# A change to a kernel

A Trainium2 kernel in raw Bass. Each change is traced through the code before it is run; then its result is given, and at the end why.

## The inputs

From the reference program:

~~~python
kernel_name = 'mk_metaformer_d4_conv_nchw256_r4_7619d2'
~~~

The reference program's inputs, by name, type and shape:

~~~text
x: float32 [16, 64, 24, 24]
L0_conv_w1: float32 [8, 64]
L0_conv_b1: float32 [8]
L0_conv_w2: float32 [64, 8]
L0_conv_b2: float32 [64]
L0_ffn_gate_w: float32 [64, 8]
L0_ffn_gate_b: float32 [8]
L0_ffn_W1: float32 [8, 64, 128]
L0_ffn_b1: float32 [8, 128]
L0_ffn_W2: float32 [8, 128, 64]
L0_ffn_b2: float32 [8, 64]
L1_conv_w1: float32 [8, 64]
L1_conv_b1: float32 [8]
L1_conv_w2: float32 [2, 128, 8]
L1_conv_b2: float32 [2, 128]
L1_ffn_Wr: float32 [64, 8]
L1_ffn_br: float32 [8]
L1_ffn_ln_g: float32 [8, 64]
L1_ffn_ln_b: float32 [8, 64]
L1_ffn_W1: float32 [8, 64, 256]
L1_ffn_b1: float32 [8, 256]
L1_ffn_W2: float32 [8, 256, 64]
L1_ffn_b2: float32 [8, 64]
L2_conv_w1: float32 [32, 64]
L2_conv_w2: float32 [64, 32]
L2_conv_w_enc: float32 [1, 64]
L2_conv_b_enc: float32 [1]
L2_ffn_router_w: float32 [8, 64]
L2_ffn_w1: float32 [8, 682, 64]
L2_ffn_w2: float32 [8, 64, 682]
L2_ffn_w3: float32 [8, 682, 64]
L3_conv_weight: float32 [64, 1, 3, 3]
L3_conv_bias: float32 [64]
L3_ffn_router_w: float32 [8, 64]
L3_ffn_w1: float32 [8, 682, 64]
L3_ffn_w2: float32 [8, 64, 682]
L3_ffn_w3: float32 [8, 682, 64]
~~~

## The kernel

This version passes the check below. Parts that the changes do not touch are left out, as marked.

~~~python
import numpy as np
import concourse.bass as bass
from concourse import mybir
from contextlib import ExitStack
FP32 = mybir.dt.float32
FP16 = mybir.dt.float16
I32 = mybir.dt.int32
ALU = mybir.AluOpType
ACT = mybir.ActivationFunctionType
AX = mybir.AxisListType
ds = bass.ds
B, C, HW = 16, 64, 24
PIX = HW * HW
P = 128
HALVES = 2
HB = B // HALVES
QS = HB // 2
NTOK = HB * PIX
NT = NTOK // P
QT = NT // 2
E, TOPK = 8, 2
ROWS = 256
SUB = ROWS // P
# ... lines 24 to 29 left out
WSCALE = 16.0
RW = 2 * C + 2
# ... lines 32 to 40 stand in the diff
BIG = 1e30
_K = {}
# ... lines 43 to 47 left out
KCOLS = _at
def constants():
    k = np.zeros((P, KCOLS), np.float32)
    p = np.arange(P)
    def put(name, a):
        k[:, _K[name][0]:_K[name][0] + _K[name][1]] = np.asarray(a, np.float32).reshape(-1, _K[name][1])
    put("ident", np.eye(P))
    put("tri", p[:, None] < p[None, :])
    put("blk", (p[:, None] // C) == (p[None, :] // C))
    put("i2", (p[:, None] % C) == np.arange(C)[None, :])
    tok = np.arange(QT)[None, :] * P + p[:, None]
    s, pix = tok // PIX, tok % PIX
    r, c = (pix // HW) % 2, pix % 2
    sr, sc = 2 * r - 1, 2 * c - 1
    sign = np.stack([np.ones_like(r), sc, sr, sr * sc], -1)
    own = s[:, :, None] == np.arange(QS)
    put("haar", own[:, :, :, None] * sign[:, :, None, :])
    put("ind", own)
    put("mask", np.stack([p < P // 2, p >= P // 2], -1))
    put("e8", (E - np.arange(E))[None])
    put("k4", (4 - np.arange(4))[None])
    put("tile", np.arange(TILES + WORD - UNROLL)[None] - 1)
    put("thr", (np.arange(MAXE) * ROWS)[None])
    return k
_S = {}
_at = 0
for _n, _w in (("c0w1", 16), ("c0w2", P), ("c0b1", 1), ("c0b2", 1), ("c1w1", 16), ("c1w2", 4 * P), ("c1b1", 1),
               ("c1b2", 4), ("c2w1", C), ("c2w2", P), ("c2we", 1), ("c2be", 1), ("c3w", 9), ("c3b", 1),
               ("r0", 16), ("r1", 16), ("r2", 16), ("r3", 16), ("rb0", E), ("rb1", E)):
# ... lines 77 to 89 stand in the diff
            return ctx.enter_context(nc.sbuf_tensor(name, shape, dt))
        def sem(name):
# ... lines 92 to 94 left out
        K = sb("K", [P, KCOLS])
        S = sb("S", [P, SCOLS])
        x = [sb(f"x{h}", [P, NT, C]) for h in range(HALVES)]
        xn = sb("xn", [P, NT, C])
        tmp = sb("tmp", [P, NT, C])
        rowsb = [sb(f"rowsb{h}", [P, NT, RW], FP16) for h in range(HALVES)]
        w01 = sb("w01", [P, 2 * E * (H0 + H1)], FP16)
# ... lines 102 to 117 stand in the diff
        wencb = sb("wencb", [P, P])
        st = sb("st", [P, 8, NT])
        lg, eq, k1, k2 = (sb(n, [P, NT, E]) for n in ("lg", "eq", "k1", "k2"))
# ... lines 121 to 145 left out
        act = [sb(f"act{i}", [P, 2 * ROWS]) for i in range(2)]
        hb = [sb(f"hb{i}", [P, 2 * ROWS]) for i in range(2)]
# ... lines 148 to 154 stand in the diff
        PW = HW + 2
        pad = w01[:, 0:2 * QS * PW * PW].bitcast(FP32).rearrange("p (s a b) -> p s a b", s=QS, a=PW)
        PB = [ctx.enter_context(nc.psum_tensor(f"bank{i}", [P, 512], FP32)) for i in range(8)]
        def kc(name, rows=P):
            return K[0:rows, _K[name][0]:_K[name][0] + _K[name][1]]
        def sc(name, p0=0, p1=P):
            return S[p0:p1, _S[name][0]:_S[name][0] + _S[name][1]]
# ... lines 162 to 185 stand in the diff
        def n_of(l, h):
            return l * HALVES + h
        def group_base(l, h):
            return sum(G[a] * TILES for a, b in order[:n_of(l, h)])
        def tile_base(l, h):
            return n_of(l, h) * TILES
# ... lines 192 to 212 left out
        def pair(t, j):
            return t[:, 2 * j:2 * j + 2, :].rearrange("p q c -> p (q c)")
# ... lines 215 to 218 left out
        def gain_view(v):
            m, k = divmod(v, 3)
            t0 = 9 * m + (0, 4, 5)[k]
# ... lines 222 to 303 stand in the diff
                ahead = AHEAD if l < 2 else 2
                def load(t, i, k):
                    r = (k + t) % UNROLL
                    wait_from(sp, s["xT_done"], i * UNROLL + (tb + k + t - UNROLL + 1))
                    sp.dma_start(xs[r][:, :].bitcast(I32), rows_d[h][ds((i * UNROLL + (k + t)) * ROWS, ROWS), :].rearrange(
                        "(p s) c -> p (s c)", s=SUB)).then_inc(xs_ld[r], 16)
                def store(i, k):
                    sp.wait_ge(s["y_done"], i * UNROLL + (tb + k + 1))
                    sp.dma_start(y_d[h][ds((i * UNROLL + k) * ROWS, ROWS), :].rearrange(
                        "(p s) c -> p (s c)", s=SUB), ysb[k][:, :]).then_inc(y_st[k], 16)
                sp.wait_ge(s["first_sent"], 16 * NT * (n + 1))
                sp.wait_ge(s["second_sent"], 16 * NT * (n + 1))
# ... lines 316 to 330 left out
                body(LOOPS - 2, last=True)
                for k in range(UNROLL + 1):
# ... lines 333 to 360 stand in the diff
                for a in range(0, per, NT * RW // 2):
                    w = min(NT * RW // 2, per - a)
                    pool.dma_start(flat[:, a:a + w], words(0)[:, 0:w]).then_inc(s["table_zero"], 16)
            pool.wait_ge(s["table_zero"], 16 * NZERO)
            def scatter(l, h):
# ... lines 366 to 370 left out
                pool.wait_ge(s["first_sent"], 16 * NT * (n + 1))
# ... lines 372 to 394 left out
        def _(a):
            turn = Turn()
            def ln():
                for t0, t1 in PARTS:
                    a.wait_ge(s["centred"], turn(s["centred"]))
                    a.activation(tmp[:, t0:t1, :], xn[:, t0:t1, :], ACT.Square).then_inc(s["squared"], 1)
                a.wait_ge(s["var_ready"], turn(s["var_ready"]))
                a.activation(st[:, 3, :], st[:, 2, :], ACT.Sqrt).then_inc(s["std_ready"], 1)
# ... lines 403 to 413 left out
            def conv(l):
# ... lines 415 to 418 left out
                elif l == 1:
                    a.wait_ge(s["hid_ps"], turn(s["hid_ps"]))
                    a.activation(mid[0:16, :], PB[4][0:16, 0:QS], ACT.Relu, bias=sc("c1b1")[0:16, :]).then_inc(s["hid_ready"], 1)
                    a.wait_ge(s["out4_ps"], turn(s["out4_ps"]))
                    for k in range(4):
                        ins = a.activation(par[:, k, :], PB[5][:, k * QS:(k + 1) * QS], ACT.Sigmoid,
                                           bias=sc("c1b2")[:, k:k + 1])
                    ins.then_inc(s["out4_ready"], 1)
                elif l == 2:
                    a.wait_ge(s["z_ps"], turn(s["z_ps"]))
                    a.activation(sm[:, 16:32], PB[1][:, 0:16], ACT.Sigmoid, bias=sc("c2be")).then_inc(s["z_ready"], 1)
                    gate_tail(C, None, None, None)
# ... lines 431 to 437 stand in the diff
                    a.wait_ge(s["xn_ready"], 2 * NP * n_of(l, h) + NP + p + 1)
# ... lines 439 to 456 stand in the diff
                def body(i):
                    es = experts(a, h, i, range(UNROLL))
                    for k in range(UNROLL):
# ... lines 460 to 463 left out
                        for c in range(chunks):
                            o = slice(c * ROWS, (c + 1) * ROWS)
                            b1 = b1T[l][:, ds(es[k] * chunks + c, 1)]
                            for dst in (hid[k % 2], hid_hl[k]):
                                ins = a.activation(dst[:, o], PB[k][:, o], ACT.Gelu, scale=1.0 / WSCALE, bias=b1)
                        ins.then_inc(s["gelu_ready"], 1)
# ... lines 470 to 472 left out
            def moe23(l, h):
# ... lines 474 to 490 left out
                def take(i, k, t):
                    r = (k + t) % UNROLL
                    a.wait_ge(s["xT_ps"], i * UNROLL + (tb + k + t + 1))
                    a.wait_ge(s["y_done"], i * UNROLL + (tb + k + t - UNROLL + 1))
# ... lines 495 to 507 left out
                take(0, 1, 0)
                body(0)
# ... lines 510 to 539 stand in the diff
            def link(ins):
                ins.then_inc(s["dve_chain"], 1)
                v.wait_ge(s["dve_chain"], turn(s["dve_chain"]))
            def bc(ap, m):
                return ap.unsqueeze(2).broadcast_to([ap.shape[0], ap.shape[1], m])
            def bt(ap, m):
# ... lines 546 to 552 stand in the diff
                    v.tensor_tensor(xn[:, t0:t1, :], xh[:, t0:t1, :], bc(st[:, 1, t0:t1], C), ALU.subtract
                                    ).then_inc(s["centred"], 1)
                for t0, t1 in PARTS:
                    v.wait_ge(s["squared"], turn(s["squared"]))
                    ins = v.tensor_reduce(st[:, 0, t0:t1], tmp[:, t0:t1, :], AX.X, ALU.add)
                link(ins)
                v.tensor_scalar(st[:, 2, :], st[:, 0, :], 1.0 / C, eps, ALU.mult, ALU.add).then_inc(s["var_ready"], 1)
                v.wait_ge(s["std_ready"], turn(s["std_ready"]))
                link(v.reciprocal(st[:, 4, :], st[:, 3, :]))
                link(v.tensor_tensor(st[:, 5, :], st[:, 4, :], st[:, 4, :], ALU.mult))
                link(v.tensor_tensor(st[:, 5, :], st[:, 5, :], st[:, 2, :], ALU.mult))
                link(v.tensor_scalar(st[:, 5, :], st[:, 5, :], -0.5, 1.5, ALU.mult, ALU.add))
                link(v.tensor_tensor(st[:, 4, :], st[:, 4, :], st[:, 5, :], ALU.mult))
                for t0, t1 in PARTS:
                    v.tensor_tensor(xn[:, t0:t1, :], xn[:, t0:t1, :], bc(st[:, 4, t0:t1], C), ALU.mult
                                    ).then_inc(s["xn_ready"], 1)
                v.wait_ge(s["xn_ready"], turn(s["xn_ready"], NP))
            def gained(dst, src, kind, op):
                for k in range(NV):
                    if k % 3 == 0:
                        v.wait_ge(s["gain_ps"], turn(s["gain_ps"]))
                    t0, t1 = gain_view(k)
# ... lines 575 to 663 left out
            def tr_out(dst_flat):
                for b, (j0, j1) in enumerate(TB):
                    v.wait_ge(s["t_ps"], turn(s["t_ps"]))
                    v.tensor_copy(dst_flat[:, j0 * P:j1 * P], PB[b][:, 0:(j1 - j0) * P]).then_inc(s["t_done"], 1)
# ... lines 668 to 682 left out
                            ins = v.tensor_scalar(img[:, smp], win, w, sc("c3b"), ALU.mult, ALU.add)
# ... lines 684 to 700 left out
            def route(l, h):
# ... lines 702 to 760 left out
                v.wait_ge(s["pos_ready"], n_of(l, h) + 1)
# ... lines 762 to 765 left out
                link(v.tensor_copy(eidw, eidr[:, WORD - 1::UNROLL]))
                for k in reversed(range(WORD - 1)):
# ... lines 768 to 800 stand in the diff
                    t = i * UNROLL + (tb + k)
                    v.wait_ge(s["y_grp"], i * (UNROLL * G[l]) + (gb + (k + 1) * G[l]))
                    wait_from(v, y_st[k], i * 16 + 16 * LOOPS * n)
                    wait_from(v, s["y_done"], t - 1)
                    y = yb[k % 2][:, :].rearrange("p (u c) -> p u c", u=SUB)
                    if l < 2:
                        src = PB[4 + k % 2][:, 0:SUB * C].rearrange("p (u c) -> p u c", u=SUB)
                        ins = v.tensor_tensor(y, src, bt(b2R[l][:, ds(e * C, C)], SUB), ALU.add)
                    else:
# ... lines 810 to 816 stand in the diff
                    r = (k + t) % UNROLL
                    v.wait_ge(s["xT_ps"], i * UNROLL + (tb + k + t + 1))
                    gv = xs[r][:, :].bitcast(FP32).rearrange("p (s c) -> p s c", s=SUB)[:, :, RW // 2 - 1]
                    if t == UNROLL - 1:
                        wait_from(v, s["y_done"], i * UNROLL + (tb + k))
                    v.tensor_scalar(gt[r][:, :], gv, 1.0 / WSCALE, None, ALU.mult)
                    v.tensor_copy(xT[r][:, :], PB[6 + r % 2][:, :].bitcast(FP16)[:, 0:ROWS]).then_inc(s["xT_done"], 1)
                def split(i, k):
                    v.wait_ge(s["gelu_ready"], i * UNROLL + (gb + k + 1))
                    w = (l + 1) * ROWS
                    p = hid_hl[k]
                    v.tensor_tensor(p[:, 2 * ROWS:2 * ROWS + w], hid[k % 2][:, 0:w], p[:, 0:w], ALU.subtract
                                    ).then_inc(s["hp_ready"], 1)
# ... lines 830 to 846 left out
                    v.tensor_tensor(p, PB[2 + q % 2][0:CH, :], p, ALU.mult).then_inc(s["prod_ready"], 1)
# ... lines 848 to 867 left out
                else:
                    body23(0, first=True)
                    middle(v, body23)
                    body23(LOOPS - 1)
# ... lines 872 to 911 stand in the diff
                for h in range(HALVES):
# ... lines 913 to 915 left out
                if l == 3:
                    wprep()
                for h in range(HALVES):
# ... lines 919 to 927 stand in the diff
            def wait_part(n, norm, j):
# ... lines 929 to 941 stand in the diff
            def conv0(n):
                pe.wait_ge(s["mixed_ready"], turn(s["mixed_ready"]))
                for smp in range(HB):
# ... lines 945 to 978 left out
                for s4 in range(QS):
                    for q in range(2):
                        r = slice(q * C, (q + 1) * C)
# ... lines 982 to 988 stand in the diff
                pe.matmul(PB[4][0:hr, 0:QS], sc(f"{c}w1"), sm[:, 20:24], start=True, stop=True).then_inc(s["hid_ps"], 1)
                pe.wait_ge(s["hid_ready"], turn(s["hid_ready"]))
            def spread(src, kind):
                for k in range(NV):
                    m, part = divmod(k, 3)
                    if part == 1:
                        at = (kind * QS + 2 * m) * C
# ... lines 996 to 1027 left out
            def conv3(n):
# ... lines 1029 to 1031 left out
                flat = tmp[:, :, :].rearrange("p t c -> p (t c)")
                transposes(lambda j: flat[:, j * P:(j + 1) * P], s["res_ps"])
            def route(l, h):
                pe.wait_ge(s["applied"], n_of(l, h) + 1)
                transposes(lambda j: pair(xn, j), s["t_ps"], n_of(l, h), 1)
                flat = tmp[:, :, :].rearrange("p t c -> p (t c)")
                for b, (j0, j1) in enumerate(TB):
                    pe.wait_ge(s["t_done"], turn(s["t_done"]))
# ... lines 1040 to 1045 left out
                pe.matmul(PB[7][:, 0:E * NT], one16[:, :], mt[:, :], start=True, stop=True).then_inc(s["rank_ps"], 1)
            def prep(l, h):
                n = n_of(l, h)
                if n > 0:
                    pe.wait_ge(s["route_ready"], n)
                if l == 0:
# ... lines 1052 to 1088 stand in the diff
                g0 = group_base(2, 0)
                width = (H0, H1)[l] if l < 2 else 0
# ... lines 1091 to 1099 left out
                def up01(i, k, t, e):
                    r = (k + t) % UNROLL
                    pe.wait_ge(s["xT_done"], i * UNROLL + (tb + k + t + 1))
                    for c in range(l + 1):
                        o = slice(c * ROWS, (c + 1) * ROWS)
                        at = ds(e * width + c * P, P)
# ... lines 1106 to 1178 left out
                pe.wait_ge(s["route_ready"], 2 * (l + 1))
# ... lines 1180 to 1188 left out
                else:
                    turn_rows(0, 0, 0)
                    turn_rows(0, 1, 0)
                    body23(0, first=True)
# ... lines 1193 to 1206 stand in the diff
                        ins = pe.matmul(PB[6][:, 2 * e + c:2 * e + c + 1], stage[1][0:C, at:at + P], lnT[0:C, E + e:E + e + 1],
# ... lines 1208 to 1257 stand in the diff
~~~

## The check

Each version is built for the chip and then run in the instruction-level simulator with its race detector on. The run must end, and the outputs must be finite and agree with the reference within bounds. A version can fail by a data race, a semaphore race, a deadlock, NaN or inf, wrong values, a read of memory that it has not written, or a refusal by the build. The simulator fills memory that was never written with NaN and refuses most reads of bytes that still belong to an earlier tile.

## Change 1, to the kernel above

~~~diff
--- before.py
+++ after.py
@@ -32,9 +32,9 @@
 H0, H1, H2 = 128, 256, 682
 CH = 114
 NCH = 6
-CH_AT = [c * CH for c in range(NCH - 1)] + [H2 - CH]
-OVERLAP = NCH * CH - H2
+HP = NCH * CH
 SPLIT = 2
+NSP, NFU = 2 * SPLIT, NCH - 2 * SPLIT
 TBANK = 4
 TB = [(b * TBANK, min(QT, (b + 1) * TBANK)) for b in range(-(-QT // TBANK))]
 EPS_C, EPS_T = 1e-6, 1e-5
@@ -77,13 +77,72 @@
     _S[_n] = (_at, _w)
     _at += _w
 SCOLS = _at
+def token_major(x):
+    a = x.reshape(HALVES, 2, QS, C, PIX).transpose(0, 2, 4, 1, 3).reshape(HALVES, QT, P, 2 * C)
+    return np.ascontiguousarray(a.transpose(0, 2, 1, 3).reshape(HALVES, P, NT * C))
+def image_major(t):
+    a = t.reshape(HALVES, P, QT, 2, C).transpose(0, 2, 1, 3, 4).reshape(HALVES, QS, PIX, 2, C)
+    return np.ascontiguousarray(a.transpose(0, 3, 1, 4, 2).reshape(B, C, HW, HW))
+def small_table(w):
+    t = np.zeros((P, SCOLS), np.float32)
+    def put(name, rows, cols, a):
+        at = _S[name][0]
+        t[rows, at + cols.start:at + cols.stop] = a
+    for q in range(2):
+        cq, hq, zq = slice(q * C, (q + 1) * C), slice(q * 8, (q + 1) * 8), slice(q * 32, (q + 1) * 32)
+        one = slice(0, 1)
+        put("c0w1", cq, hq, w["L0_conv_w1"].T)
+        put("c0w2", hq, cq, w["L0_conv_w2"].T)
+        put("c0b1", hq, one, w["L0_conv_b1"][:, None])
+        put("c0b2", cq, one, w["L0_conv_b2"][:, None])
+        put("c1w1", cq, hq, w["L1_conv_w1"].T)
+        put("c1b1", hq, one, w["L1_conv_b1"][:, None])
+        put("c1b2", cq, slice(0, 4), w["L1_conv_b2"].reshape(2, C, 2).transpose(1, 0, 2).reshape(C, 4))
+        for k in range(2):
+            for i in range(2):
+                at = (2 * k + i) * P + q * C
+                put("c1w2", hq, slice(at, at + C), w["L1_conv_w2"][k].reshape(C, 2, 8)[:, i, :].T)
+        put("c2w1", cq, zq, w["L2_conv_w1"].T)
+        put("c2w2", zq, cq, w["L2_conv_w2"].T)
+        put("c2we", cq, one, w["L2_conv_w_enc"].T)
+        put("c3w", cq, slice(0, 9), w["L3_conv_weight"].reshape(C, 9))
+        put("c3b", cq, one, w["L3_conv_bias"][:, None])
+        put("r0", cq, hq, w["L0_ffn_gate_w"])
+        put("r1", cq, hq, w["L1_ffn_Wr"])
+        put("r2", cq, hq, w["L2_ffn_router_w"].T)
+        put("r3", cq, hq, w["L3_ffn_router_w"].T)
+    every = slice(0, P)
+    put("c2be", every, slice(0, 1), w["L2_conv_b_enc"][None, :])
+    put("rb0", every, slice(0, E), w["L0_ffn_gate_b"][None, :])
+    put("rb1", every, slice(0, E), w["L1_ffn_br"][None, :])
+    return t
+def bias_table(w):
+    ln = [np.concatenate([w[f"L1_ffn_ln_{n}"].T] * 2, 0) for n in ("g", "b")]
+    b1 = [w["L0_ffn_b1"].T, w["L1_ffn_b1"].reshape(2 * E, P).T]
+    b2 = [np.broadcast_to(w[f"L{l}_ffn_b2"].reshape(1, E * C), (P, E * C)) for l in (0, 1)]
+    return np.ascontiguousarray(np.concatenate(b1 + ln + b2, 1))
+def narrow_experts(w, l):
+    up = np.concatenate([w[f"L{l}_ffn_W1"].transpose(1, 0, 2).reshape(C, -1)] * 2, 0)
+    w2 = w[f"L{l}_ffn_W2"].reshape(E, -1, P, C).transpose(2, 0, 1, 3).reshape(P, -1)
+    return np.ascontiguousarray(np.concatenate([up, w2], 1))
+def wide_experts(w, l):
+    pad = HP - H2
+    ups = []
+    for n in ("w1", "w3"):
+        u = np.pad(w[f"L{l}_ffn_{n}"], ((0, 0), (0, pad), (0, 0))).transpose(2, 0, 1).reshape(C, E * HP)
+        ups.append(np.concatenate([u, u], 0))
+    d = np.pad(w[f"L{l}_ffn_w2"], ((0, 0), (0, 0), (0, pad))).transpose(2, 0, 1).reshape(NCH, CH, E, C)
+    split = d[:NSP].transpose(1, 2, 0, 3).reshape(CH, E * NSP * C)
+    plain = d[NSP:].transpose(1, 2, 0, 3).reshape(CH, E * NFU * C)
+    return (np.ascontiguousarray(np.concatenate(ups, 1)),
+            np.ascontiguousarray(np.concatenate([split, plain], 1)))
 class Turn:
     def __init__(self):
         self.n = {}
     def __call__(self, sem, by=1):
         self.n[id(sem)] = self.n.get(id(sem), 0) + by
         return self.n[id(sem)]
-def program(nc, I, konst, out):
+def program(nc, I, out):
     ctx = ExitStack()
     with ctx:
         def sb(name, shape, dt=FP32):
@@ -102,16 +161,16 @@
         wA = {0: w01[:, 0:E * H0], 1: w01[:, 2 * E * H0:2 * E * H0 + E * H1]}
         wB = {0: w01[:, E * H0:2 * E * H0], 1: w01[:, 2 * E * H0 + E * H1:]}
         wD = {0: sb("w0d", [P, E * 2 * C], FP16), 1: sb("w1d", [P, E * 4 * C], FP16)}
-        b1T = {0: sb("b1T0", [P, E]), 1: sb("b1T1", [P, 2 * E])}
-        b2R = {0: sb("b2R0", [P, E * C]), 1: sb("b2R1", [P, E * C])}
+        bias = sb("bias_sb", [P, 5 * E + 2 * E * C])
+        b1T = {0: bias[:, 0:E], 1: bias[:, E:3 * E]}
+        lnT = bias[:, 3 * E:5 * E]
+        b2R = {l: bias[:, 5 * E + l * E * C:5 * E + (l + 1) * E * C] for l in (0, 1)}
         gA, gB = sb("gA", [P, E * NCH * CH], FP16), sb("gB", [P, E * NCH * CH], FP16)
         uA, uB = sb("uA", [P, E * NCH * CH], FP16), sb("uB", [P, E * NCH * CH], FP16)
-        NSP, NFU = 2 * SPLIT, NCH - 2 * SPLIT
         dW = sb("dW", [CH, E * NSP * 2 * C], FP16)
         dV = dW[:, :].rearrange("p (k s c) -> p k s c", s=2, c=C)
         dF = sb("dF", [CH, E * NFU * C])
-        stage = [sb(f"stage{i}", [P, E * NCH * C]) for i in range(2)]
-        lnT = sb("lnT", [P, 2 * E])
+        stage = [sb(f"stage{i}", [P, E * (H1 + 2 * C)]) for i in range(2)]
         id16, tri16, one16 = (sb(n, [P, P], FP16) for n in ("id16", "tri16", "one16"))
         onef = sb("onef", [P, 2])
         i15 = sb("i15", [P, C])
@@ -148,7 +207,9 @@
         prod = act + hb
         hl = [sb(f"hl{i}", [P, 4 * ROWS], FP16) for i in range(SPLIT)]
         hid = hb
-        w2_in = {0: stage[0][:, E * H0:E * (H0 + C)], 1: stage[0][:, E * (H0 + C):E * (H0 + 3 * C)]}
+        NARROW = {0: E * (H0 + C), 1: E * (H1 + 2 * C)}
+        up_in = {0: stage[0][:, 0:E * H0], 1: stage[1][:, 0:E * H1]}
+        w2_in = {0: stage[0][:, E * H0:NARROW[0]], 1: stage[1][:, E * H1:NARROW[1]]}
         hid_hl = [t[:, :] for t in hl] + [t[:, :].bitcast(FP16) for t in act]
         yb = [sb(f"yb{i}", [P, SUB * C]) for i in range(2)]
         ysb = [sb(f"ysb{i}", [P, SUB * C]) for i in range(UNROLL)]
@@ -162,24 +223,21 @@
         ident = kc("ident")
         PARTS = [(0, 4 * TBANK), (4 * TBANK, NT)]
         NP = len(PARTS)
-        names = ("const_ld small_ld zeroed rows_zero x_ld0 x_ld1 dve_chain consts_done xin_ps xin_done centred squared "
+        names = ("const_ld small_ld rows_zero x_ld0 x_ld1 dve_chain consts_done centred squared "
                  "var_ready std_ready xn_ready mixed_ready sums_ps rows_ready cov_ps diag_ready tr_ps normv_ready "
                  "norm_root ns_ready ns_ps col_ps v_ready hid_ps hid_ready gate_ps gate_ready gain_ps applied "
                  "pool_ps out4_ps out4_ready gate_wide par_ready band_ps band_ready z_ps z_ready t_ps t_done "
                  "split_hi logits_ps logit_shift exp_ready onehot_ready rank_ps pos_ready route_ready first_sent second_gate second_sent "
                  "first_added xT_ps xT_done h_ps s_ready hp_ready y_grp y_done "
-                 "stage_ld0 stage_ld1 stage_used wt_ps w_hi w_lo gelu_ready prod_ready hi_ready conv_done res_ps stored "
-                 "b_ld b_ps b_done l1b_ps w01_done table_zero").split()
+                 "stage_ld0 stage_ld1 stage_used w_hi w_lo gelu_ready prod_ready hi_ready conv_done res_ps stored "
+                 "bias_ld b_done l1b_ps w01_done table_zero").split()
         s = {n: sem(n) for n in names}
         xs_ld = [sem(f"xs_ld{i}") for i in range(UNROLL)]
         second_added = [sem(f"second_added{p}") for p in range(NP)]
         y_st = [sem(f"y_st{i}") for i in range(UNROLL)]
         block = ctx.enter_context(nc.Block())
         NL = 4
-        WT_BANKS = 30
-        def wt_after(k):
-            return 6 * (k + 1) if 0 <= k < 4 else 24 + 3 * (k - 3) if k >= 4 else 3 * (k + 1)
-        SMALL = 16 * (2 * 20 + 3)
+        PIECES, UPW = 5, E // 2 * HP
         NZERO = HALVES * -(-(TILES * ROWS // P * RW) // (NT * RW))
         G = [1, 1, 3, 3]
         order = [(l, h) for l in range(NL) for h in range(HALVES)]
@@ -222,82 +280,27 @@
             return t0, t0 + (4, 1, 4)[k]
         NV = 6
         GAIN_BANKS = [(6, 7), (0, 1), (2, 3), (4, 5)]
-        def small_weights():
-            small, later = [], []
-            for q in range(2):
-                cq, hq = slice(q * C, (q + 1) * C), slice(q * 8, (q + 1) * 8)
-                small += [
-                    (sc("c0w1")[cq, hq], I["L0_conv_w1"].rearrange("o c -> c o")),
-                    (sc("c0w2")[hq, cq], I["L0_conv_w2"].rearrange("c o -> o c")),
-                    (sc("c0b1")[hq, :], I["L0_conv_b1"].rearrange("(c o) -> c o", o=1)),
-                    (sc("c0b2")[cq, :], I["L0_conv_b2"].rearrange("(c o) -> c o", o=1)),
-                    (sc("r0")[cq, hq], I["L0_ffn_gate_w"]),
-                ]
-                later += [
-                    (sc("c1w1")[cq, hq], I["L1_conv_w1"].rearrange("o c -> c o")),
-                    (sc("c1b1")[hq, :], I["L1_conv_b1"].rearrange("(c o) -> c o", o=1)),
-                    (sc("c1b2")[cq, :].rearrange("p (k t) -> p k t", k=2), I["L1_conv_b2"].rearrange("k (c t) -> c k t", t=2)),
-                    (sc("c2w1")[cq, q * 32:(q + 1) * 32], I["L2_conv_w1"].rearrange("o c -> c o")),
-                    (sc("c2w2")[q * 32:(q + 1) * 32, cq], I["L2_conv_w2"].rearrange("c o -> o c")),
-                    (sc("c2we")[cq, :], I["L2_conv_w_enc"].rearrange("o c -> c o")),
-                    (sc("c3w")[cq, :], I["L3_conv_weight"].rearrange("c o a b -> c (o a b)")),
-                    (sc("c3b")[cq, :], I["L3_conv_bias"].rearrange("(c o) -> c o", o=1)),
-                    (sc("r1")[cq, hq], I["L1_ffn_Wr"]),
-                    (sc("r2")[cq, hq], I["L2_ffn_router_w"].rearrange("e c -> c e")),
-                    (sc("r3")[cq, hq], I["L3_ffn_router_w"].rearrange("e c -> c e")),
-                ]
-                for k in range(2):
-                    for t in range(2):
-                        v = sc("c1w2")[hq, (2 * k + t) * P + q * C:(2 * k + t) * P + (q + 1) * C]
-                        later.append((v, I["L1_conv_w2"][k].rearrange("(c t) h -> t h c", t=2)[t]))
-            small.append((sc("rb0"), I["L0_ffn_gate_b"].partition_broadcast(P)))
-            later.append((sc("c2be"), I["L2_conv_b_enc"].partition_broadcast(P)))
-            later.append((sc("rb1"), I["L1_ffn_br"].partition_broadcast(P)))
-            return small, later
         @block.sync
         def _(sp):
             turn = Turn()
-            sp.dma_start(K[:, :], konst).then_inc(s["const_ld"], 16)
-            for h in range(HALVES):
-                for q in range(2):
-                    b0 = h * HB + q * QS
-                    dst = (xn, tmp)[h][q * C:(q + 1) * C, :, :].rearrange("p t c -> p (t c)").rearrange(
-                        "p (s n) -> p s n", s=QS)
-                    sp.dma_start(dst, I["x"][b0:b0 + QS].rearrange("s c a b -> c s (a b)")).then_inc(s[f"x_ld{h}"], 16)
+            sp.dma_start(x[0][:, :, :].rearrange("p t c -> p (t c)"), I["tokens"][0]).then_inc(s["x_ld0"], 16)
+            sp.dma_start(K[:, :], I["konst"]).then_inc(s["const_ld"], 16)
+            sp.dma_start(S[:, :], I["small"]).then_inc(s["small_ld"], 16)
+            sp.dma_start(x[1][:, :, :].rearrange("p t c -> p (t c)"), I["tokens"][1]).then_inc(s["x_ld1"], 16)
+            sp.dma_start(bias[:, :], I["bias"]).then_inc(s["bias_ld"], 16)
             for l in (0, 1):
-                sp.dma_start(w2_in[l].rearrange("p (e k c) -> p e k c", e=E, c=C),
-                             I[f"L{l}_ffn_W2"].rearrange("e (k p) c -> p e k c", p=P)).then_inc(s["b_ld"], 16)
-                sp.dma_start(b2R[l][:, :], I[f"L{l}_ffn_b2"].rearrange("e c -> (e c)").partition_broadcast(P)
-                             ).then_inc(s["b_ld"], 16)
-            sp.dma_start(act[0][0:E, 0:P], I["L0_ffn_b1"]).then_inc(s["b_ld"], 16)
-            sp.dma_start(act[1][0:2 * E, 0:P], I["L1_ffn_b1"].rearrange("e (k p) -> (e k) p", p=P)).then_inc(s["b_ld"], 16)
-            for d in range(2):
-                sp.dma_start(act[0][0:E, P + d * C:P + (d + 1) * C], I["L1_ffn_ln_g"]).then_inc(s["b_ld"], 16)
-                sp.dma_start(act[1][0:E, P + d * C:P + (d + 1) * C], I["L1_ffn_ln_b"]).then_inc(s["b_ld"], 16)
-            for l, w in ((0, H0), (1, H1)):
-                for d in range(2):
-                    sp.dma_start(stage[l][d * C:(d + 1) * C, 0:E * w].rearrange("p (e n) -> p e n", e=E),
-                                 I[f"L{l}_ffn_W1"].rearrange("e d n -> d e n")).then_inc(s[f"stage_ld{l}"], 16)
+                sp.dma_start(stage[l][:, 0:NARROW[l]], I[f"narrow{l}"]).then_inc(s[f"stage_ld{l}"], 16)
             def load_stage(l, pieces):
                 for k in pieces:
                     if l == 2 and k < 2:
-                        sp.wait_ge(s["stage_used"], 2)
+                        sp.wait_ge(s["stage_used"], k + 1)
                     else:
-                        sp.wait_ge(s["wt_ps"], (l - 2) * WT_BANKS + wt_after(k - 2))
+                        sp.wait_ge(s["w_lo"], (l - 2) * PIECES + max(k - 1, 0))
                     if k < 4:
-                        w = I[f"L{l}_ffn_{('w1', 'w3')[k // 2]}"][4 * (k % 2):4 * (k % 2 + 1)]
-                        v = stage[k % 2][0:CH, :].rearrange("p (k e d c) -> p k e d c", k=NCH, e=4, d=2)
-                        for c in range(NCH):
-                            for d in range(2):
-                                sp.dma_start(v[:, c, :, d, :], w[:, CH_AT[c]:CH_AT[c] + CH, :].rearrange("e p c -> p e c")
-                                             ).then_inc(s[f"stage_ld{k % 2}"], 16)
+                        dst, src = stage[k % 2][:, 0:UPW], I[f"up{l}"][:, k * UPW:(k + 1) * UPW]
                     else:
-                        w = I[f"L{l}_ffn_w2"][4 * (k - 4):4 * (k - 3)]
-                        sp.dma_start(stage[k % 2][0:C, 0:4 * H2].rearrange("p (e n) -> p e n", e=4),
-                                     w.rearrange("e c n -> c e n")).then_inc(s[f"stage_ld{k % 2}"], 16)
-            sp.wait_ge(s["zeroed"], 1)
-            for dst, src in small_weights()[1]:
-                sp.dma_start(dst, src, allow_slow_non_contiguous=True).then_inc(s["small_ld"], 16)
+                        dst, src = stage[k % 2][0:CH, 0:E * NCH * C], I[f"down{l}"]
+                    sp.dma_start(dst, src).then_inc(s[f"stage_ld{k % 2}"], 16)
             load_stage(2, range(2))
             def moe(l, h):
                 n, tb = n_of(l, h), tile_base(l, h)
@@ -333,28 +336,25 @@
                     store(*divmod((LOOPS - 1) * UNROLL - 1 + k, UNROLL))
             for l in range(NL):
                 if l == 3:
-                    load_stage(3, range(2, 6))
+                    load_stage(3, range(1, 5))
                 for h in range(HALVES):
                     moe(l, h)
                 if l == 0:
-                    load_stage(2, range(2, 6))
-                    load_stage(3, range(2))
+                    load_stage(2, range(2, 5))
+                    load_stage(3, range(1))
             for h in range(HALVES):
-                for q in range(2):
-                    b0 = h * HB + q * QS
-                    sp.wait_ge(s["t_done"], (NL * HALVES + HALVES + h + 1) * len(TB))
-                    src = (xn, tmp)[h][q * C:(q + 1) * C, :, :].rearrange("p t c -> p (t c)").rearrange(
-                        "p (s n) -> p s n", s=QS)
-                    sp.dma_start(out[b0:b0 + QS].rearrange("s c a b -> c s (a b)"), src).then_inc(s["stored"], 16)
-            sp.wait_ge(s["stored"], 16 * 2 * HALVES)
+                for p, (t0, t1) in enumerate(PARTS):
+                    sp.wait_ge(second_added[p], 16 * (t1 - t0) * (n_of(NL - 1, h) + 1))
+                    sp.dma_start(out[h].rearrange("p (t c) -> p t c", c=C)[:, t0:t1, :], x[h][:, t0:t1, :]
+                                 ).then_inc(s["stored"], 16)
+            sp.wait_ge(s["stored"], 16 * NP * HALVES)
         @block.gpsimd
         def _(pool):
-            pool.memset(S[:, :], 0.0).then_inc(s["zeroed"], 1)
             pool.memset(rowsb[0][:, :, :], 0.0).then_inc(s["rows_zero"], 1)
             pool.memset(onef[:, :], 1.0).then_inc(s["rows_zero"], 1)
             pool.wait_ge(s["rows_zero"], 2)
             for h in range(HALVES):
-                pool.wait_ge(s[f"x_ld{h}"], 32)
+                pool.wait_ge(s[f"x_ld{h}"], 16)
             for h in range(HALVES):
                 flat = rows_d[h].rearrange("(p r) c -> p (r c)", p=P)
                 per = TILES * ROWS // P * (RW // 2)
@@ -431,7 +431,7 @@
             def prep(l, h):
                 ln()
                 if n_of(l, h) == 0:
-                    a.wait_ge(s["small_ld"], SMALL)
+                    a.wait_ge(s["small_ld"], 16)
                 conv(l)
                 ln()
                 for p, (t0, t1) in enumerate(PARTS):
@@ -439,18 +439,18 @@
                     a.activation(rowsb[h][:, t0:t1, 0:C], xn[:, t0:t1, :], ACT.Copy).then_inc(s["split_hi"], 1)
                 a.wait_ge(s["logit_shift"], turn(s["logit_shift"]))
                 a.activation(ex[:, :], ex[:, :], ACT.Exp).then_inc(s["exp_ready"], 1)
-            def wprep():
-                for k in range(2):
-                    for b in range(12):
-                        a.wait_ge(s["wt_ps"], turn(s["wt_ps"]))
-                        dst = (gA, uA)[k][:, b * 4 * CH:(b + 1) * 4 * CH]
-                        a.activation(dst, PB[b % 4][:, 0:4 * CH], ACT.Copy, scale=WSCALE).then_inc(s["w_hi"], 1)
-                for k in range(2):
-                    for b in range(2):
-                        a.wait_ge(s["wt_ps"], turn(s["wt_ps"]))
-                        a.activation(dV[:, (2 * k + b) * 8:(2 * k + b + 1) * 8, 0, :], PB[4 + (3 * k + b) % 2][0:CH, :].rearrange(
-                            "p (k c) -> p k c", c=C), ACT.Copy, scale=WSCALE).then_inc(s["w_hi"], 1)
-                    turn(s["wt_ps"])
+            def wprep(l):
+                if l == 3:
+                    a.wait_ge(s["y_done"], tile_base(3, 0))
+                for k in range(PIECES):
+                    a.wait_ge(s[f"stage_ld{k % 2}"], 16 * turn(s[f"stage_ld{k % 2}"]))
+                    if k < 4:
+                        dst = (gA, uA)[k // 2][:, k % 2 * UPW:(k % 2 + 1) * UPW]
+                        src = stage[k % 2][:, 0:UPW]
+                    else:
+                        dst = dV[:, :, 0, :]
+                        src = stage[0][0:CH, 0:E * NSP * C].rearrange("p (k c) -> p k c", c=C)
+                    a.activation(dst, src, ACT.Copy, scale=WSCALE).then_inc(s["w_hi"], 1)
             def moe01(l, h):
                 gb = group_base(l, h)
                 chunks = l + 1
@@ -510,30 +510,26 @@
                 middle(a, body)
                 body(LOOPS - 1, last=True)
             def first_weights():
-                for l, w in ((0, H0), (1, H1)):
+                for l in (0, 1):
                     if l == 0:
-                        a.wait_ge(s["stage_ld0"], 32)
+                        a.wait_ge(s["stage_ld0"], 16 * turn(s["stage_ld0"]))
                     else:
                         a.wait_ge(s["w01_done"], 1)
-                    a.activation(wA[l][:, :], stage[l][:, 0:E * w], ACT.Copy, scale=WSCALE).then_inc(s["w_hi"], 1)
-                a.wait_ge(s["b_ld"], 16 * 10)
-                for l in (0, 1):
+                        turn(s["stage_ld1"])
+                    a.activation(wA[l][:, :], up_in[l], ACT.Copy, scale=WSCALE)
                     a.activation(wD[l][:, :].rearrange("p (k s c) -> p k s c", s=2, c=C)[:, :, 0, :],
                                  w2_in[l].rearrange("p (k c) -> p k c", c=C), ACT.Copy, scale=WSCALE).then_inc(s["w_hi"], 1)
-            a.wait_ge(s["zeroed"], 1)
-            for dst, src in small_weights()[0]:
-                a.dma_start(dst, src, allow_slow_non_contiguous=True).then_inc(s["small_ld"], 16)
             for l in range(NL):
                 for h in range(HALVES):
                     prep(l, h)
                     if l == 0 and h == 0:
                         first_weights()
                 if l == 3:
-                    wprep()
+                    wprep(l)
                 for h in range(HALVES):
                     (moe01 if l < 2 else moe23)(l, h)
                 if l == 0:
-                    wprep()
+                    wprep(2)
         @block.vector
         def _(v):
             turn = Turn()
@@ -546,7 +542,9 @@
                 return ap.unsqueeze(1).broadcast_to([ap.shape[0], m, ap.shape[1]])
             def ln(xh, eps, added=None):
                 for p, (t0, t1) in enumerate(PARTS):
-                    if added is not None:
+                    if isinstance(added, str):
+                        v.wait_ge(s[added], 16)
+                    elif added is not None:
                         v.wait_ge(second_added[p], 16 * (t1 - t0) * (added + 1))
                     link(v.tensor_reduce(st[:, 0, t0:t1], xh[:, t0:t1, :], AX.X, ALU.add))
                     link(v.tensor_scalar(st[:, 1, t0:t1], st[:, 0, t0:t1], 1.0 / C, None, ALU.mult))
@@ -768,33 +766,25 @@
                     link(v.scalar_tensor_tensor(eidw, eidw, float(E), eidr[:, k:k + TILES - UNROLL + 1:UNROLL], ALU.mult, ALU.add))
                 v.tensor_copy(eid[h][:, :], eidw).then_inc(s["route_ready"], 1)
             def prep(l, h):
-                ln(x[h], EPS_C, n_of(l - 1, h) if l > 0 else None)
+                ln(x[h], EPS_C, n_of(l - 1, h) if l > 0 else f"x_ld{h}")
                 (conv0, conv1, conv2, conv3)[l](x[h], h)
                 if n_of(l, h) == 0:
                     v.wait_ge(s["table_zero"], 16 * NZERO)
                 ln(x[h], EPS_T)
                 route(l, h)
             def wprep():
-                for k in range(2):
-                    for b in range(12):
-                        v.wait_ge(s["w_hi"], turn(s["w_hi"]))
-                        hi = (gA, uA)[k][:, b * 4 * CH:(b + 1) * 4 * CH]
-                        lo = (gB, uB)[k][:, b * 4 * CH:(b + 1) * 4 * CH]
-                        v.scalar_tensor_tensor(lo, PB[b % 4][:, 0:4 * CH], WSCALE, hi, ALU.mult, ALU.subtract
+                for k in range(PIECES):
+                    v.wait_ge(s["w_hi"], turn(s["w_hi"]))
+                    if k < 4:
+                        hi, lo = ((gA, gB), (uA, uB))[k // 2]
+                        at = slice(k % 2 * UPW, (k % 2 + 1) * UPW)
+                        v.scalar_tensor_tensor(lo[:, at], stage[k % 2][:, 0:UPW], WSCALE, hi[:, at], ALU.mult, ALU.subtract
                                                ).then_inc(s["w_lo"], 1)
-                for k in range(2):
-                    for b in range(2):
-                        v.wait_ge(s["w_hi"], turn(s["w_hi"]))
-                        at = slice((2 * k + b) * 8, (2 * k + b + 1) * 8)
-                        v.scalar_tensor_tensor(dV[:, at, 1, :], PB[4 + (3 * k + b) % 2][0:CH, :].rearrange(
-                            "p (k c) -> p k c", c=C), WSCALE, dV[:, at, 0, :], ALU.mult, ALU.subtract).then_inc(s["w_lo"], 1)
-                    v.wait_ge(s["wt_ps"], turn(s["wt_ps"], 27 if k == 0 else 3))
-                    v.tensor_scalar(dF[:, k * 512:(k + 1) * 512], PB[4 + (3 * k + 2) % 2][0:CH, :], WSCALE, None, ALU.mult
-                                    ).then_inc(s["w_lo"], 1)
-                v.wait_ge(s["w_lo"], turn(s["w_lo"], 30))
-                last = dF[0:OVERLAP, :].rearrange("p (e k c) -> p e k c", e=E, k=NFU)[:, :, NFU - 1, :]
-                v.memset(last, 0.0).then_inc(s["w_lo"], 1)
-                turn(s["w_lo"])
+                    else:
+                        src = stage[0][0:CH, 0:E * NSP * C].rearrange("p (k c) -> p k c", c=C)
+                        v.scalar_tensor_tensor(dV[:, :, 1, :], src, WSCALE, dV[:, :, 0, :], ALU.mult, ALU.subtract)
+                        v.tensor_scalar(dF[:, :], stage[0][0:CH, E * NSP * C:E * NCH * C], WSCALE, None, ALU.mult
+                                        ).then_inc(s["w_lo"], 1)
             def moe(l, h):
                 n, tb, gb = n_of(l, h), tile_base(l, h), group_base(l, h)
                 def evict(i, k, e=None):
@@ -810,7 +800,7 @@
                         src = PB[4 + k % 2][:, 0:SUB * 2 * C].rearrange("p (u s c) -> p u c s", u=SUB, s=2)
                         ins = v.tensor_reduce(y, src, AX.X, ALU.add)
                     ins.then_inc(s["b_done"], 1)
-                    v.wait_ge(s["b_done"], t + 4)
+                    v.wait_ge(s["b_done"], t + 2)
                     v.tensor_tensor(ysb[k][:, :].rearrange("p (u c) -> p u c", u=SUB), y, bc(gt[k][:, :], C), ALU.mult
                                     ).then_inc(s["y_done"], 1)
                 def take(i, k, t):
@@ -872,40 +862,26 @@
                     evict(LOOPS - 1, UNROLL - 2)
                     evict(LOOPS - 1, UNROLL - 1)
             def first_weights():
-                v.wait_ge(s["b_ps"], 1)
-                v.tensor_copy(b1T[0][:, :], PB[5][:, 0:E])
-                link(v.tensor_copy(b1T[1][:, :], PB[5][:, 64:64 + 2 * E]))
-                v.tensor_copy(lnT[:, :], PB[5][:, 128:128 + 2 * E]).then_inc(s["b_done"], 1)
-                v.wait_ge(s["b_done"], 1)
                 v.wait_ge(s["l1b_ps"], 1)
-                v.tensor_tensor(b1T[1][:, :], b1T[1][:, :], PB[6][:, 0:2 * E], ALU.add).then_inc(s["b_done"], 1)
+                v.tensor_tensor(b1T[1], b1T[1], PB[6][:, 0:2 * E], ALU.add)
                 for e in range(E):
                     ins = v.tensor_scalar(stage[1][:, e * H1:(e + 1) * H1], stage[1][:, e * H1:(e + 1) * H1], lnT[:, e:e + 1],
                                           None, ALU.mult)
                 ins.then_inc(s["w01_done"], 1)
-                for l, w in ((0, H0), (1, H1)):
-                    v.wait_ge(s["w_hi"], turn(s["w_hi"]))
-                    link(v.scalar_tensor_tensor(wB[l][:, :], stage[l][:, 0:E * w], WSCALE, wA[l][:, :], ALU.mult, ALU.subtract))
-                v.wait_ge(s["b_ld"], 16 * 10)
                 for l in (0, 1):
                     v.wait_ge(s["w_hi"], turn(s["w_hi"]))
+                    v.scalar_tensor_tensor(wB[l][:, :], up_in[l], WSCALE, wA[l][:, :], ALU.mult, ALU.subtract)
                     wv = wD[l][:, :].rearrange("p (k s c) -> p k s c", s=2, c=C)
                     v.scalar_tensor_tensor(wv[:, :, 1, :], w2_in[l].rearrange("p (k c) -> p k c", c=C), WSCALE, wv[:, :, 0, :],
                                            ALU.mult, ALU.subtract).then_inc(s["stage_used"], 1)
-                    v.tensor_scalar(b2R[l][:, :], b2R[l][:, :], WSCALE, None, ALU.mult)
-                v.wait_ge(s["small_ld"], SMALL)
+                    v.tensor_scalar(b2R[l], b2R[l], WSCALE, None, ALU.mult)
+                v.wait_ge(s["small_ld"], 16)
                 v.tensor_scalar(wencb[:, :], kc("blk"), sc("c2we"), None, ALU.mult).then_inc(s["b_done"], 1)
             v.wait_ge(s["const_ld"], 16)
             v.tensor_copy(id16[:, :], ident)
             v.tensor_copy(tri16[:, :], kc("tri"))
             v.memset(one16[:, :], 1.0)
             v.tensor_scalar(i15[:, :], kc("i2"), 1.5, None, ALU.mult).then_inc(s["consts_done"], 1)
-            for h in range(HALVES):
-                for b, (j0, j1) in enumerate(TB):
-                    v.wait_ge(s["xin_ps"], turn(s["xin_ps"]))
-                    xv = x[h][:, 2 * j0:2 * j1, :].rearrange("p t c -> p (t c)")
-                    v.tensor_copy(xv, PB[b][:, 0:(j1 - j0) * P]).then_inc(s["xin_done"], 1)
-            v.wait_ge(s["xin_done"], turn(s["xin_done"], HALVES * len(TB)))
             v.wait_ge(s["rows_zero"], 2)
             v.wait_ge(s["consts_done"], 1)
             for l in range(NL):
@@ -919,9 +895,6 @@
                     moe(l, h)
                 if l == 0:
                     wprep()
-            for h in range(HALVES):
-                flat = (xn, tmp)[h][:, :, :].rearrange("p t c -> p (t c)")
-                tr_out(flat)
         @block.tensor
         def _(pe):
             turn = Turn()
@@ -929,13 +902,10 @@
                 for p, (t0, _) in enumerate(PARTS):
                     if 2 * j == t0:
                         pe.wait_ge(s["xn_ready"], NP * (2 * n + norm) + p + 1)
-            def transposes(src, sem_ps, n=None, norm=0, last=None):
+            def transposes(src, sem_ps, n=None, norm=0):
                 for b, (j0, j1) in enumerate(TB):
                     if n is not None:
                         wait_part(n, norm, j0)
-                    for p, (t0, t1) in enumerate(PARTS):
-                        if last is not None and 2 * j0 == t0:
-                            pe.wait_ge(second_added[p], 16 * (t1 - t0) * (last + 1))
                     for j in range(j0, j1):
                         ins = pe.transpose(PB[b][:, (j - j0) * P:(j - j0 + 1) * P], src(j), ident)
                     ins.then_inc(sem_ps, 1)
@@ -982,7 +952,7 @@
                         ins = pe.matmul(PB[2][r, s4:s4 + 1], nsY[r, s4, :], onef[r, 0:1], start=True, stop=True)
                 ins.then_inc(s["col_ps"], 1)
                 if n == 0:
-                    pe.wait_ge(s["small_ld"], SMALL)
+                    pe.wait_ge(s["small_ld"], 16)
                 gate_tail("c0", 16)
             def hidden(c, hr):
                 pe.wait_ge(s["v_ready"], turn(s["v_ready"]))
@@ -1052,37 +1022,6 @@
                     pe.wait_ge(s["xn_ready"], NP * (2 * n + 1))
                 (conv0, conv1, conv2, conv3)[l](n)
                 route(l, h)
-            stage_n = [2, 2]
-            def wprep(l):
-                lo = turn(s["w_lo"], 0)
-                pe.wait_ge(s["y_done"], tile_base(1, 0) if l == 0 else tile_base(l, 0))
-                for k in range(4):
-                    stage_n[k % 2] += 2 * NCH
-                    pe.wait_ge(s[f"stage_ld{k % 2}"], 16 * stage_n[k % 2])
-                    vv = stage[k % 2][0:CH, :].rearrange("p (k e m) -> p e k m", k=NCH, e=4)
-                    for b in range(6):
-                        n = 6 * k + b
-                        if n >= 4:
-                            pe.wait_ge(s["w_lo"], lo + n - 3)
-                        for i in range(4):
-                            e, c = divmod(4 * b + i, NCH)
-                            ins = pe.matmul(PB[n % 4][:, i * CH:(i + 1) * CH], vv[:, e, c, :], ident[0:CH, 0:CH],
-                                            start=True, stop=True)
-                        ins.then_inc(s["wt_ps"], 1)
-                for k in range(2):
-                    stage_n[k] += 1
-                    pe.wait_ge(s[f"stage_ld{k}"], 16 * stage_n[k])
-                    for b in range(3):
-                        n = 3 * k + b
-                        if n >= 2:
-                            pe.wait_ge(s["w_lo"], lo + 24 + n - 1)
-                        for i in range(8):
-                            e, c = divmod(8 * b + i, NSP) if b < 2 else (i // NFU, NSP + i % NFU)
-                            src = stage[k][0:C, e * H2 + CH_AT[c]:e * H2 + CH_AT[c] + CH]
-                            ins = pe.transpose(PB[4 + n % 2][0:CH, i * C:(i + 1) * C], src, ident[0:C, 0:C])
-                        ins.then_inc(s["wt_ps"], 1)
-                turn(s["w_lo"], 31)
-                pe.wait_ge(s["w_lo"], lo + 31)
             def moe(l, h):
                 n, tb, gb = n_of(l, h), tile_base(l, h), group_base(l, h)
                 g_ = G[l]
@@ -1193,14 +1132,9 @@
                     middle(pe, body23)
                     body23(LOOPS - 1, last=True)
             def first_weights():
-                pe.wait_ge(s["b_ld"], 16 * 10)
                 pe.wait_ge(s["route_ready"], 1)
-                pe.transpose(PB[5][:, 0:E], act[0][0:E, 0:P], ident[0:E, 0:E])
-                pe.transpose(PB[5][:, 64:64 + 2 * E], act[1][0:2 * E, 0:P], ident[0:2 * E, 0:2 * E])
-                pe.transpose(PB[5][:, 128:128 + E], act[0][0:E, P:2 * P], ident[0:E, 0:E])
-                pe.transpose(PB[5][:, 128 + E:128 + 2 * E], act[1][0:E, P:2 * P], ident[0:E, 0:E]).then_inc(s["b_ps"], 1)
-                pe.wait_ge(s["b_done"], 1)
-                pe.wait_ge(s["stage_ld1"], 32)
+                pe.wait_ge(s["bias_ld"], 16)
+                pe.wait_ge(s["stage_ld1"], 16)
                 for e in range(E):
                     for c in range(2):
                         at = e * H1 + c * P
@@ -1208,50 +1142,31 @@
                                         start=True, stop=True)
                 ins.then_inc(s["l1b_ps"], 1)
             pe.wait_ge(s["const_ld"], 16)
-            for h in range(HALVES):
-                pe.wait_ge(s[f"x_ld{h}"], 32)
-                src = (xn, tmp)[h][:, :, :].rearrange("p t c -> p (t c)")
-                for b, (j0, j1) in enumerate(TB):
-                    if h:
-                        pe.wait_ge(s["xin_done"], b + 1)
-                    for j in range(j0, j1):
-                        ins = pe.transpose(PB[b][:, (j - j0) * P:(j - j0 + 1) * P], src[:, j * P:(j + 1) * P], ident)
-                    ins.then_inc(s["xin_ps"], 1)
             for l in range(NL):
                 for h in range(HALVES):
                     prep(l, h)
                     if l == 0 and h == 0:
                         first_weights()
                 if l == 3:
-                    wprep(l)
+                    pe.wait_ge(s["w_lo"], 2 * PIECES)
                 for h in range(HALVES):
                     moe(l, h)
                 if l == 0:
-                    wprep(l)
-            pe.wait_ge(s["y_done"], tile_base(NL, 0))
-            for h in range(HALVES):
-                if h:
-                    pe.wait_ge(s["t_done"], turn(s["t_done"], len(TB)))
-                transposes(lambda j: pair(x[h], j), s["t_ps"], last=n_of(NL - 1, h))
-_NAMES = ["x"] + [f"L0_conv_{n}" for n in ("w1", "b1", "w2", "b2")] + \
-    [f"L0_ffn_{n}" for n in ("gate_w", "gate_b", "W1", "b1", "W2", "b2")] + \
-    [f"L1_conv_{n}" for n in ("w1", "b1", "w2", "b2")] + \
-    [f"L1_ffn_{n}" for n in ("Wr", "br", "ln_g", "ln_b", "W1", "b1", "W2", "b2")] + \
-    [f"L2_conv_{n}" for n in ("w1", "w2", "w_enc", "b_enc")] + [f"L2_ffn_{n}" for n in ("router_w", "w1", "w2", "w3")] + \
-    ["L3_conv_weight", "L3_conv_bias"] + [f"L3_ffn_{n}" for n in ("router_w", "w1", "w2", "w3")]
+                    pe.wait_ge(s["w_lo"], PIECES)
 def kernel(**inputs):
     import concourse.bacc as bacc
     from concourse.bass_utils import run_bass_kernel_spmd
+    w = {name: np.asarray(a) for name, a in inputs.items()}
+    arrays = {"tokens": token_major(w["x"]), "konst": constants(), "small": small_table(w), "bias": bias_table(w)}
+    for l in (0, 1):
+        arrays[f"narrow{l}"] = narrow_experts(w, l)
+    for l in (2, 3):
+        arrays[f"up{l}"], arrays[f"down{l}"] = wide_experts(w, l)
     nc = bacc.Bacc("TRN2", target_bir_lowering=False, num_devices=1)
-    arrays, aps = {}, {}
-    for name in _NAMES:
-        arr = np.ascontiguousarray(inputs[name])
-        arrays[f"in_{name}"] = arr
-        aps[name] = nc.dram_tensor(f"in_{name}", arr.shape, mybir.dt.from_np(arr.dtype), kind="ExternalInput").ap()
-    k = constants()
-    arrays["konst"] = k
-    konst = nc.dram_tensor("konst", k.shape, FP32, kind="ExternalInput").ap()
-    out = nc.dram_tensor("out", (B, C, HW, HW), FP32, kind="ExternalOutput").ap()
-    program(nc, aps, konst, out)
+    aps = {}
+    for name, arr in arrays.items():
+        aps[name] = nc.dram_tensor(name, arr.shape, mybir.dt.from_np(arr.dtype), kind="ExternalInput").ap()
+    out = nc.dram_tensor("out", (HALVES, P, NT * C), FP32, kind="ExternalOutput").ap()
+    program(nc, aps, out)
     r = run_bass_kernel_spmd(nc, [arrays], core_ids=[0])
-    return r.results[0]["out"]
+    return image_major(r.results[0]["out"])
~~~

### Trace

1. Inventory in diff order.
 - Header: `CH_AT` and `OVERLAP` go, `HP = 684` comes, and `NSP = 4`, `NFU = 2` become globals.
 - Host packers: `token_major`, `image_major`, `small_table`, `bias_table`, `narrow_experts`, `wide_experts`.
 - Buffers: one `bias` tensor holds `b1T`, `lnT` and `b2R`. `w2_in[1]` moves to `stage[1]`.
 - Names: `zeroed`, `xin_*`, `wt_ps`, `b_ld` and `b_ps` leave; `bias_ld` arrives.
 - Sync: single loads for x, K, S, bias and narrow weights; `load_stage` now has five pieces; output is stored straight from `x[h]`.
 - Pool: the S memset goes, and `x_ld` waits become 16.
 - Scalar, vector, tensor: `wprep` copies from `stage` instead of from PSUM; `first_weights` is shorter; the `b_done` wait becomes `t + 2`; initial and final transposes go.

2. Token layout. The numbers are QS=4, PIX=576, QT=18, NT=36. The input reshapes to (2,2,4,64,576) = (h,q,s,c,pix), then (h,s,pix,q,c), then (h,18,128,128), and then p goes outside j. So `x[h][p, 2j+q, c]` holds token j*128+p of image h*8+q*4+s. The deleted load put channel q*C+c on partitions, and the transpose of block j gave the same placement. `image_major` undoes each axis in turn: (h,j,p,q,c), (h,s,pix,q,c), (h,q,s,c,pix). Both directions agree.

3. Does `small_table` match the deleted views? `c1b2`: (2,128) to (2,64,2) to (c,k,t), the same as "k (c t) -> c k t". `c1w2` column (2k+i)*128+q*64 takes `[k].reshape(C,2,8)[:,i,:].T`, shape 8 by 64, as before. `c2w1` goes to columns q*32 and `c2w2` to rows q*32. `r0` and `r1` are untransposed, `r2` and `r3` transposed, as in the old list. Zeros elsewhere come from `np.zeros`, replacing the memset; the whole of S is one DMA.

4. Bias columns: 8 + 16 + 8 + 8 = 40 = 5E, then 512 and 512. The slices 0:8, 8:24, 24:40 and 40+l*512 fit that order. The old separate tensors held the same 1064 columns, so space does not grow. `stage` is 8*(256+128)=3072 columns, equal to the former 8*6*64.

5. Who orders the bias DMA before readers? PE waits `bias_ld` at 16, issues the `l1b_ps` matmuls, and the vector engine waits `l1b_ps` before touching `b1T`, `lnT` and `b2R`. Scalar reads of `b1T` in `moe01` come through PE results issued after that wait. PB[6] for these matmuls is free after `route_ready` 1; its next PE writer, in prep(0,1), follows `xn_ready` increments made after the vector read of PB[6].

6. Narrow weights. Stage 0 needs 8*192=1536 columns and stage 1 needs 3072. Scalar waits `stage_ld0` at 16, writes `wA[0]` and `wD[0]` hi, and increments `w_hi` only on the second. Both are on the strict FIFO scalar queue, and the vector waits for the later one's completion. For l=1 scalar waits `w01_done`, which descends from PE's `stage_ld1` 16 wait. The vector's in-place scaling of `stage[1]` reaches its own later read through `w01_done`, scalar, then `w_hi` 2: a full semaphore path, as the Trainium skill's Vector page demands for a same-engine read after write. `w_hi` gives 2 here; the vector takes two turns.

7. `b_done` count. Remaining increments: one for `wencb`, one per evict. At t=0 the value is 2 and the wait is 2; at t=TILES it is TILES+2, wait the same; the last behaves alike. The old three fixed increments became one, so `t + 4` to `t + 2` is exact. Other waits on `b_done`, if any, are in left-out lines.

8. Stage recycling, layer 2. Piece 0 waits `stage_used` 1: the vector increments it after reading both parts of `stage[0]`, having waited for scalar's reads. Piece 1 waits for 2. Piece 2 waits `w_lo` 1 (piece 0 used), piece 3 waits 2, piece 4 waits 3. Layer 3: piece 0 waits 5 (piece 4 done with `stage[0]`), piece 1 waits 5, piece 2 waits 6, piece 3 waits 7, piece 4 waits 8. Every wait covers the previous owner of that slot.

9. Completion counts. `stage_ld0` after its DMAs: 16, 32, 48, 64, 80, 96, 112. Scalar's turns: 1 in first_weights, 2, 3, 4 in `wprep(2)`, and 5, 6, 7 in `wprep(3)`. `stage_ld1`: 16, 32, 48, 64, 80, with scalar's bare `turn` consuming the first, then 32, 48, 64, 80. No two DMAs on one of these semaphores are in flight together, since each successor waits for use of its predecessor. This avoids the mixed-completion hazard of the DMA page.

10. Is there a cycle? Sync issues pieces 2 to 4 after moe(0,1); scalar and vector enter their `wprep` after their own moe(0,1). PE waits `w_lo` 5. In layer 3 sync loads pieces 1 to 4 before moe(3,0), while scalar and vector run `wprep` before moe too; scalar first waits `y_done` at `tile_base(3,0)`, already produced by layers 0 to 2. Nothing waits on a later item.

11. Overwrite of gA, uA, dW for layer 3: the `y_done` wait means all layer 2 tiles were evicted, hence PE's reads are over. The vector's gB, uB, dF writes follow `w_hi`. For layer 2 these buffers have no earlier printed user. PE waits 10 before moe(3,0).

12. Wide packing. `up` column is e*684 + hidden; the old destination block (e*6+c)*114 is identical for chunks 0 to 4. Chunk 5 now holds 570..681 plus two zero rows, where it held an overlap. The down rows are padded with zeros too, so removal of the `dF[0:OVERLAP]` memset loses nothing. UPW=4*684=2736 fits 3072, and 2*2736=5472 equals gA. Down: split (CH, e, 4, C) is 2048 columns, plain (CH, e, 2, C) 1024; `dV` index e*4+c and `dF` index e*2+(c-4) match the deleted `divmod`.

13. Operand legality: scalar and vector copies now read SBUF fp32 and write fp16 SBUF. Two-input vector operations start at partition 0 on both inputs. No PSUM is involved in the copies from `stage`.

14. Start-up. With `xin_done` gone, `ln` waits `x_ld0` or `x_ld1` at 16 before reading `x[h]`. PE's first work waits `xn_ready`. Could scalar use S early? It waits `small_ld` 16 before `conv`, and PE before `gate_tail`. Pool's `words(0)` zeroing still precedes scalar's `rowsb` writes through `table_zero`.

15. Final store. Sync waits `second_added[p]` at 16*16*(6+h+1) and 16*20*(6+h+1), the thresholds PE used before transposing the same `x[h]` range. Whether halves mix on that semaphore depends on left-out pool lines, though `ln` in layers 1 to 3 uses the same form of wait. Four stores give 64 = 16*NP*HALVES, waited. The removed `tr_out` and PE transposes leave together, so no `t_ps` or `t_done` count is orphaned.

16. Weighing. No count, layout or reuse fault was found. The riskiest new access is scalar's early overwrite of gA/uA/dW in layer 3, closed by `a.wait_ge(s["y_done"], tile_base(3, 0))`; next is the direct store from `x[h]`, closed by `sp.wait_ge(second_added[p], ...)`. Residual doubt lies in left-out users of `b_done` or of `second_added`. The forecast is a pass.

Verdict before the run: it passes the check (chance of passing: 84 in 100).

### Result

The version passed the check. It also gave the right result on a Trainium2 chip.

## Why change 1 passed

A near version failed with a data race:

~~~text
PsumBankConflict: PSUM bank conflict (core 0): DVE READ(bank6) and the earlier PE WRITE(bank6) both use PSUM bank 6, partitions 0-31, and nothing orders them: the earlier instruction is PE instruction #253 and engine DVE is only synchronized with PE instructions through #239.
Prior Instruction I-16606 :  PE Matmult out=[dt.float32@bank6_set+13:[[512, 128], [1, 1]]] in=[dt.float32@bias_sb_set+38:[[1064, 64], [1, 1]], dt.float32@stage1_set+1664:[[3072, 64], [1, 128]]] start_tensor_calc=True stop_tensor_calc=True tile_size=(64, 128) tile_position=(0, 0) 
[cut]
~~~

From that version to this one:

~~~diff
--- before.py
+++ after.py
@@ -1133,4 +1133,5 @@
                     body23(LOOPS - 1, last=True)
             def first_weights():
+                pe.wait_ge(s["route_ready"], 1)
                 pe.wait_ge(s["bias_ld"], 16)
                 pe.wait_ge(s["stage_ld1"], 16)
~~~

The delicate place is the tensor engine's `first_weights`. Its matmuls write `PB[6]`, a bank that the vector engine also reads during prep(0,0). The change deletes the transposes into `PB[5]` and the `b_ld` and `b_done` waits around them, but keeps `pe.wait_ge(s["route_ready"], 1)`. `route_ready` is incremented by the vector's `v.tensor_copy(eid[h][:, :], eidw)`, which closes `route`, so the vector reads issued before it are over when the wait passes.

The near version lacks only that wait. `bias_ld` and `stage_ld1` report DMAs and say nothing about the vector engine. The message names a DVE read of bank 6 and PE instruction #253, with DVE synchronized only through #239. The write's operands fit e=6, c=1: output column 13, bias column 24+8+6=38, stage column 6*256+128=1664. That is the last but two of the 16 matmuls. The DVE reader is not named. It is likely a read of a routing result inside the vector's `route(0, 0)`, whose lines are left out; the tensor engine's own `route` has already waited on `applied`.

The rule comes from the message and from the PSUM page: two engines must not use one bank and quadrant unordered. The near version on a chip: not run. In the kernel before the change the same `route_ready` wait stood ahead of these matmuls.

The trace in hindsight. The forecast was right. Step 5 decided it: "PB[6] for these matmuls is free after `route_ready` 1". It gave that in one clause, without naming the vector reader or what the wait covers, and step 16 ranked the gA/uA/dW overwrite and the output store as riskier.

Step 13 is false in "write fp16 SBUF": `dF` is declared without a dtype, so the `v.tensor_scalar(dF[:, :], ...)` copy writes fp32.

Step 5 (order of the vector's `first_weights` and prep(0,1)), step 7 (other `b_done` waits) and step 15 (`second_added`) rested on left-out lines. The simulator pass finds no race there in this version, and the chip run gave the right result.

To carry over. When a change strips a block of PSUM work and its waits down to input-load waits, list for each remaining matmul the last reader of its bank on another engine, and find the wait that covers that reader; here the waits on `bias_ld` and `stage_ld1` do not.
